# A change to a kernel

A Trainium2 kernel in raw Bass. Each change is traced through the code before it is run; then its result is given, and at the end why.

## The inputs

From the reference program:

~~~python
kernel_name = 'mk_macaron_d4_jaxref_r8_a52e1c'
~~~

The reference program's inputs, by name, type and shape:

~~~text
L0_attn_x: float32 [8, 256, 128]
L0_attn_w_qkv: float32 [128, 384]
L0_attn_w_out: float32 [128, 128]
L0_ffn_wqkv: float32 [2, 128, 1536]
L0_ffn_q_scale: float32 [2, 64]
L0_ffn_k_scale: float32 [2, 64]
L0_ffn_wo: float32 [2, 512, 128]
L0_ffn_ln_g: float32 [2, 128]
L0_ffn_ln_b: float32 [2, 128]
L0_ffn_w1: float32 [2, 128, 682]
L0_ffn_b1: float32 [2, 682]
L0_ffn_w2: float32 [2, 341, 128]
L0_ffn_b2: float32 [2, 128]
L1_attn_w_qkv: float32 [128, 384]
L1_attn_b_qkv: float32 [384]
L1_attn_w_out: float32 [128, 128]
L1_attn_b_out: float32 [128]
L1_ffn_W_fc: float32 [512, 128]
L1_ffn_W_proj: float32 [128, 512]
L2_attn_random_phases: float32 [128]
L2_attn_W_mag: float32 [128, 128]
L2_attn_b_mag: float32 [128]
L2_attn_W_q: float32 [128, 128]
L2_attn_b_q: float32 [128]
L2_attn_ln_g: float32 [512]
L2_attn_ln_b: float32 [512]
L2_attn_W1: float32 [256, 512]
L2_attn_b1: float32 [256]
L2_attn_W2: float32 [128, 256]
L2_attn_b2: float32 [128]
L2_ffn_W: float32 [128, 128]
L2_ffn_b: float32 [128]
L2_ffn_V_r: float32 [128, 32]
L2_ffn_C: float32 [128, 32]
L3_attn_gamma: float32 [128]
L3_attn_w_qkva: float32 [384, 128]
L3_ffn_ln1_g: float32 [128]
L3_ffn_ln1_b: float32 [128]
L3_ffn_ln2_g: float32 [128]
L3_ffn_ln2_b: float32 [128]
L3_ffn_mha_wq: float32 [2, 128, 16, 8]
L3_ffn_mha_bq: float32 [2, 16, 8]
L3_ffn_mha_wk: float32 [2, 128, 16, 8]
L3_ffn_mha_bk: float32 [2, 16, 8]
L3_ffn_mha_wv: float32 [2, 128, 16, 8]
L3_ffn_mha_bv: float32 [2, 16, 8]
L3_ffn_mha_wo: float32 [2, 16, 8, 128]
L3_ffn_mha_bo: float32 [2, 128]
L3_ffn_mha_rw: float32 [128, 2]
L3_ffn_mha_rb: float32 [2]
L3_ffn_ffn_rw: float32 [128, 8]
L3_ffn_ffn_rb: float32 [8]
L3_ffn_fw1: float32 [8, 128, 256]
L3_ffn_fw2: float32 [8, 256, 128]
~~~

## The kernel

This version passes the check below. Parts that the changes do not touch are left out, as marked.

~~~python
from contextlib import ExitStack
import numpy as np
import concourse.bass as bass
from concourse import mybir
F32 = mybir.dt.float32
BF16 = mybir.dt.bfloat16
U32 = mybir.dt.uint32
ALU = mybir.AluOpType
ACT = mybir.ActivationFunctionType
AXX = mybir.AxisListType.X
P = 128
BATCH, SEQ = 8, 256
TOKENS = BATCH * SEQ
CHUNK = 512
NCHUNK = TOKENS // CHUNK
PER = CHUNK // SEQ
# ... lines 17 to 64 left out
        self.sem, self.base = sem, base
# ... lines 66 to 69 left out
        self.eng, self.sem, self.n = eng, sem, 0
    def did(self, inst):
        inst.then_inc(self.sem, 1)
        self.n += 1
    def wait_ge(self):
        self.eng.wait_ge(self.sem, self.n)
# ... lines 76 to 85 left out
def seqs(ap, n=PER):
    return ap.rearrange("p (b s) -> p b s", b=n)
def table(ap, n=PER):
# ... lines 89 to 91 left out
class Kern:
    def __init__(self, nc, ctx, ins, out):
# ... lines 94 to 104 left out
        self.probs = self.sbuf("probs", [P, 16 * BATCH])
# ... lines 106 to 135 left out
    def C(self, name):
# ... lines 137 to 146 left out
    def sig(self, name, per):
        return self.k.flag(name, per)
    def wait_ge(self, eng, flag, n):
        if n > 0:
            eng.wait_ge(flag.sem, flag.at(n))
# ... lines 152 to 159 left out
    def sync(self, eng):
        pass
class Norm(Stage):
    def __init__(self, k, src, dst, eps, sq, sd, scale=None, shift=None):
        super().__init__(k, "norm")
        self.src, self.dst, self.eps, self.sq, self.sd, self.scale, self.shift = src, dst, eps, sq, sd, scale, shift
        self.centered, self.squared, self.summed = self.sig("centered", NCHUNK), self.sig("squared", NCHUNK), self.sig("summed", NCHUNK)
        self.logged, self.inverted = self.sig("logged", NCHUNK), self.sig("inverted", NCHUNK)
        self.done = self.sig("done", NCHUNK)
    def sig(self, name, per):
        return self.k.flag(f"norm_{name}", per)
    def wait_done(self, eng, c):
        self.wait_ge(eng, self.done, c + 1)
    def tensor(self, eng, src_ready=None):
        k, ps = self.k, self.k.ps
        for c in range(NCHUNK + 1):
            if c < NCHUNK:
                if src_ready is not None:
                    src_ready(eng, c)
                k.mm(ps[:, 2 * c, :], k.K("center"), self.src[:, chunk(c)]).then_inc(self.centered.sem, 1)
            if c > 0:
                self.wait_ge(eng, self.squared, c)
                k.mm(ps[:, 2 * c - 1, :], k.K("mean"), self.sq[:, chunk(c - 1)]).then_inc(self.summed.sem, 1)
    def scalar(self, eng):
        k, ps, S = self.k, self.k.ps, self.k.nc.scalar
        S.preload_act_table_set("natural_log_exp_and_others")
        for c in range(NCHUNK + 1):
            if c < NCHUNK:
                self.wait_ge(eng, self.centered, c + 1)
                S.activation(self.sq[:, chunk(c)], ps[:, 2 * c, :], ACT.Square).then_inc(self.squared.sem, 1)
            if c > 0:
                sd = self.sd[:, chunk(c - 1)]
                self.wait_ge(eng, self.summed, c)
                S.activation(sd, ps[:, 2 * c - 1, :], ACT.Ln, bias=k.C(self.eps)).then_inc(self.logged.sem, 1)
                self.wait_ge(eng, self.logged, c)
                S.activation(sd, sd, ACT.Exp, scale=-0.5).then_inc(self.inverted.sem, 1)
    def vector(self, eng, ch):
        k, ps, V = self.k, self.k.ps, self.k.nc.vector
        for c in range(NCHUNK):
            self.wait_ge(eng, self.inverted, c + 1)
            d = self.dst[:, chunk(c)]
            if self.scale is None:
                h = V.tensor_tensor(d, ps[:, 2 * c, :], self.sd[:, chunk(c)], ALU.mult)
            else:
                ch.did(V.scalar_tensor_tensor(d, ps[:, 2 * c, :], k.C(self.scale), self.sd[:, chunk(c)], ALU.mult, ALU.mult))
                ch.wait_ge()
                h = V.tensor_scalar(d, d, k.C(self.shift), None, ALU.add)
            h.then_inc(self.done.sem, 1)
def shift_scalar(S, src, dst, cs):
    return S.activation(dst[0:64, cs], src[0:64, cs], ACT.Copy)
def shift_vector(V, src, dst, cs):
    dv, sv = seqs(dst[64:P, cs]), seqs(src[64:P, cs])
    V.memset(dv[:, :, 0:1], 0.0)
    return V.tensor_copy(dv[:, :, 1:SEQ], sv[:, :, 0:SEQ - 1])
class L0Norm(Stage):
    def __init__(self, k):
        super().__init__(k, "l0_norm")
        self.norm = Norm(k, k.X, k.X0, "eps5", self.arena.take(TOKENS), self.arena.take(TOKENS))
    def tensor(self, eng, ch):
        self.norm.tensor(eng)
    def scalar(self, eng, ch):
        self.norm.scalar(eng)
    def vector(self, eng, ch):
        self.norm.vector(eng, ch)
class L0Attend(Stage):
    GROUPS, BLOCKS, TILES = 2 * BATCH, 8, 4
    def __init__(self, k, l):
        super().__init__(k, "l0_attend")
        a = self.arena
        self.l, self.w = l, f"L0f{l}"
        self.H = [a.take(CHUNK) for _ in range(2)]
        self.tabs = [a.take(2 * SEQ).rearrange("p (t s) -> p t s", t=2) for _ in range(4)]
        self.y = [a.take(self.BLOCKS * CHUNK).rearrange("p (i s) -> p i s", i=self.BLOCKS) for _ in range(2)]
        self.prod = [a.take(2 * CHUNK).rearrange("p (t s) -> p t s", t=2) for _ in range(3)]
        self.sq = [a.take(CHUNK) for _ in range(self.BLOCKS)]
        self.sums = self.sq[2]
        self.va = [a.take(3 * INNER).rearrange("p (x c) -> p x c", x=3) for _ in range(3)]
        self.prob = [a.take(4 * SEQ).rearrange("p (j t s) -> p j t s", j=4, t=2) for _ in range(2)]
        self.probT = [a.take(2 * SEQ).rearrange("p (j t s) -> p j t s", j=2, t=2) for _ in range(4)]
        self.oT = [a.take(4 * SEQ).rearrange("p (j s) -> p j s", j=4) for _ in range(2)]
        self.rn = [a.take(64).rearrange("p (x m) -> p x m", x=4) for _ in range(2)]
        self.mx, self.negm, self.total, self.rinv = ([a.take(8) for _ in range(2)] for _ in range(4))
        C, N, G = NCHUNK, self.BLOCKS * NCHUNK, self.GROUPS
# ... lines 243 to 249 stand in the diff
        self.exped, self.inverted, self.scaled, self.turned, self.turn_copied = (
            self.sig(n, 2 * G) for n in ("exped", "inverted", "scaled", "turned", "turn_copied"))
        self.summed, self.added = self.sig("summed", BATCH), self.sig("added", BATCH)
    def steps(self):
        for G in range(-4, self.GROUPS + 3):
            yield G, G // 4 + 1, G % 4
    def batch_at(self, G):
        return (G - 4) // 2 if G >= 4 and G % 2 == 0 else None
    def live(self, G):
        return 0 <= G < self.GROUPS
    def project(self, eng, c, i):
        k, n = self.k, self.BLOCKS * c + i
        if i == 0:
            self.wait_ge(eng, self.low_shifted, c + 1)
            self.wait_ge(eng, self.high_shifted, c + 1)
        if i < 2:
            self.wait_ge(eng, self.v_copied, self.TILES * c - 1 + i)
        else:
            self.wait_ge(eng, self.squared, n - 1)
            self.wait_ge(eng, self.rotated, n - 1)
        k.mm(k.ps[:, 4 + i % 2, :], k.wp(self.w, "qkv")[:, i * P:(i + 1) * P], self.H[c % 2]).then_inc(self.projected.sem, 1)
    def value(self, eng, c, m):
        k, at = self.k, m * P
        if m < 2:
            self.wait_ge(eng, self.squared, self.BLOCKS * c + 7 + m)
            self.wait_ge(eng, self.rotated, self.BLOCKS * c + 7 + m)
        else:
            self.wait_ge(eng, self.v_copied, self.TILES * c + m - 1)
        k.mm(k.ps[:, 4 + m % 2, :], self.H[c % 2][:, at:at + P], k.wp(self.w, "qkv")[:, 2 * INNER:3 * INNER]).then_inc(self.valued.sem, 1)
    def norm_sums(self, eng, c):
        k = self.k
        self.wait_ge(eng, self.squared, self.BLOCKS * (c + 1))
        self.wait_ge(eng, self.normed, 4 * c)
        for half in range(2):
            for m in range(4):
                o = k.mm(k.ps[32 * m:32 * m + 32, 7, :], k.K("headsum"), self.sq[2 * m + half], start=half == 0, stop=half == 1)
        o.then_inc(self.norm_summed.sem, 1)
    def score(self, eng, G):
        k, ps, mm = self.k, self.k.ps, self.k.mm
        b, g, at = G // 2, G % 2, G // 2 % PER * SEQ
        y = self.y[b // PER % 2]
        self.wait_ge(eng, self.placed, self.BLOCKS * (b // PER) + 4)
        self.wait_ge(eng, self.normed, G + 1)
        self.wait_ge(eng, self.exped, 2 * G)
        for j in range(4):
            mm(ps[:, j, 0:SEQ], k.ident_b[:], k.local, stop=False)
        for half in range(2):
            for j in range(4):
                rows = slice(32 * j, 32 * j + 32)
                mm(ps[:, j, 0:P], y[rows, 2 * g + half, at:at + P], y[rows, 4 + 2 * g + half, at:at + P], start=False, stop=half == 1)
        for half in range(2):
            for w in range(2):
                q0 = at + P + w * WINDOW
                for j in range(4):
                    rows = slice(32 * j, 32 * j + 32)
                    o = mm(ps[w * WINDOW:(w + 1) * WINDOW, j, P:SEQ], y[rows, 2 * g + half, q0:q0 + WINDOW], self.keys(y[rows, 4 + 2 * g + half, at:at + SEQ], w),
                           start=False, stop=half == 1)
        o.then_inc(self.scored.sem, 1)
    def keys(self, y, w):
        parts = y.rearrange("p (x s) -> p x s", s=WINDOW)
        return parts[:, 2:4] if w else parts[:, 2:0:-1]
    def turn(self, eng, q):
        k, G, p = self.k, q // 2, q % 2
        self.wait_ge(eng, self.scaled, q + 1)
        if p:
            self.wait_ge(eng, self.turn_copied, q)
        else:
            self.wait_ge(eng, self.o_copied, G)
        self.wait_ge(eng, self.added, (G - 1) // 2)
        for j in range(2):
            for t in range(2):
                o = k.nc.tensor.transpose(k.ps[:, 6, (2 * j + t) * P:(2 * j + t + 1) * P], self.prob[G % 2][:, 2 * p + j, t, :], k.K("ident"))
        o.then_inc(self.turned.sem, 1)
    def weigh(self, eng, G):
# ... lines 324 to 330 stand in the diff
            for x, (t, s0, n) in enumerate(((0, 0, P), (1, 0, WINDOW), (1, WINDOW, WINDOW))):
                for j in range(2):
                    h, at = 4 * g + 2 * p + j, p * SEQ + t * P + s0
                    o = mm(k.ps[L0_DIM * j:L0_DIM * (j + 1), 6, at:at + n], va[:, x, h * L0_DIM:(h + 1) * L0_DIM], pt[:, j, t, s0:s0 + n])
        o.then_inc(self.weighed.sem, 1)
    def sum_heads(self, eng, b):
        k = self.k
        self.wait_ge(eng, self.o_copied, min(2 * b + 3, self.GROUPS))
        for j in range(4):
            o = k.mm(k.ps[:, 6, 0:SEQ], k.wp(self.w, "wo")[:, j * P:(j + 1) * P], self.oT[b % 2][:, j, :], start=j == 0, stop=j == 3)
        o.then_inc(self.summed.sem, 1)
    def tensor(self, eng, ch):
        k, ps = self.k, self.k.ps
        if self.r < DEPTH:
            eng.wait_ge(k.loaded[self.w], 16)
        for G, c, r in self.steps():
            ahead = c < NCHUNK
            if self.live(G):
                self.score(eng, G)
            if self.batch_at(G) is not None:
                self.sum_heads(eng, self.batch_at(G))
            if r == 2 and ahead:
                self.norm_sums(eng, c)
            if ahead and r < 2:
                self.piece(eng, c, r, 0)
            if self.live(G - 1):
                self.turn(eng, 2 * G - 2)
            if ahead:
                self.piece(eng, c, r, r < 2)
            if ahead and r == 2:
                self.wait_ge(eng, self.norm_copied, c + 1)
                for x in range(4):
                    o = k.nc.tensor.transpose(ps[:, 7, x * P:(x + 1) * P], self.sums[:, x * P:(x + 1) * P], k.K("ident"))
                o.then_inc(self.columned.sem, 1)
            if ahead and r == 3:
                self.spread_norms(eng, c, 0)
            if self.live(G - 1):
                self.turn(eng, 2 * G - 1)
            if ahead:
                self.piece(eng, c, r, 2 if r < 2 else 1)
            if ahead and r == 3:
                self.spread_norms(eng, c, 1)
            if self.live(G - 1):
                self.weigh(eng, G - 1)
            if ahead and r < 2:
                self.piece(eng, c, r, 3)
    def spread_norms(self, eng, c, b):
        k = self.k
        self.wait_ge(eng, self.widened, PER * c + b + 1)
        self.wait_ge(eng, self.normed, 2 * (PER * c + b))
        for g in range(2):
            for t in range(2):
                at, wide = g * SEQ + t * P, (2 * t + g) * P
                o = k.nc.tensor.transpose(k.ps[:, 7, at:at + P], self.sq[b][:, wide:wide + P], k.K("ident"))
        o.then_inc(self.spread.sem, 1)
    def piece(self, eng, c, r, n):
        if r < 2:
            self.project(eng, c, 4 * r + n)
        else:
            self.value(eng, c, 2 * (r - 2) + n)
    def exps(self, eng, G, p):
        k, S = self.k, self.k.nc.scalar
        b, g = G // 2, G % 2
        rn = self.rn[b // PER % 2]
        if p == 0:
            self.wait_ge(eng, self.topped, G + 1)
        self.wait_ge(eng, self.turned, 2 * (G - 2) + p + 1)
        for j in (2 * p, 2 * p + 1):
            for t in range(2):
                at = 2 * j + t
                o = S.activation(self.prob[G % 2][:, j, t, :], k.ps[:, j, t * P:(t + 1) * P], ACT.Exp, bias=self.negm[G % 2][:, at:at + 1],
                                 scale=rn[:, 2 * (b % PER) + t, 4 * g + j:4 * g + j + 1], accum_out=self.total[G % 2][:, at:at + 1])
        o.then_inc(self.exped.sem, 1)
    def square(self, eng, c, i):
        n = self.BLOCKS * c + i
        self.wait_ge(eng, self.projected, n + 1)
        self.wait_ge(eng, self.norm_summed, c)
        self.wait_ge(eng, self.spread, PER * c)
        self.k.nc.scalar.activation(self.sq[i], self.k.ps[:, 4 + i % 2, :], ACT.Square).then_inc(self.squared.sem, 1)
    def shift_low(self, eng, c):
        self.wait_ge(eng, self.valued, self.TILES * (c - 1))
        shift_scalar(self.k.nc.scalar, self.k.X0[:, chunk(c)], self.H[c % 2], slice(0, CHUNK)).then_inc(self.low_shifted.sem, 1)
    def scalar(self, eng, ch):
        k, ps, S = self.k, self.k.ps, self.k.nc.scalar
        self.shift_low(eng, 0)
        for G, c, r in self.steps():
            ahead = c < NCHUNK
            if ahead and r == 2:
# ... lines 419 to 422 left out
            if ahead and r < 2:
# ... lines 424 to 427 left out
            if ahead and r == 2:
                self.wait_ge(eng, self.columned, c + 1)
                rows = ps[:, 7, :].rearrange("p (x m d) -> p x m d", x=4, m=4)[:, :, :, 0:4]
                S.activation(self.rn[c % 2].rearrange("p x (m d) -> p x m d", m=4), rows, ACT.Sqrt, bias=k.C("zero")).then_inc(self.rooted.sem, 1)
# ... lines 432 to 436 left out
            if ahead and r < 2:
# ... lines 438 to 441 left out
    def rotate(self, eng, c, i):
# ... lines 443 to 446 left out
        x = self.k.ps[:, 4 + i % 2, :].rearrange("p (b s) -> p b s", b=PER).unsqueeze(1).to_broadcast([P, 2, PER, SEQ])
        tab = self.tabs[2 * (i // 4) + i % 2].unsqueeze(2).to_broadcast([P, 2, PER, SEQ])
        self.k.nc.vector.tensor_tensor(self.prod[n % 3].rearrange("p t (b s) -> p t b s", b=PER), x, tab, ALU.mult).then_inc(self.rotated.sem, 1)
    def value_copy(self, eng, c, m):
        b = PER * c + m // 2
        self.wait_ge(eng, self.valued, self.TILES * c + m + 1)
        self.wait_ge(eng, self.weighed, 2 * (b - 2))
        self.k.nc.vector.tensor_copy(self.va[b % 3][:, 2 * (m % 2), :], self.k.ps[:, 4 + m % 2, :]).then_inc(self.v_copied.sem, 1)
# ... lines 455 to 462 left out
    def shift_high(self, eng, c):
        self.wait_ge(eng, self.valued, self.TILES * (c - 1))
# ... lines 465 to 468 left out
    def vector(self, eng, ch):
        k, ps, V, l = self.k, self.k.ps, self.k.nc.vector, self.l
        self.shift_high(eng, 0)
        for x, name in enumerate("qk"):
            cos, sin = k.K(f"cos_{name}"), k.K(f"sin_{name}")
            for half in range(2):
                tab, col = self.tabs[2 * x + half], k.C(f"L0_{name}s{l}_{half}")
                V.tensor_scalar(tab[:, 0, :], cos, col, None, ALU.mult)
                t = V.tensor_scalar(tab[:, 1, :], sin, col, -1.0 if half else 1.0, ALU.mult, ALU.mult)
        ch.did(t)
        ch.wait_ge()
        for G, c, r in self.steps():
            ahead = c < NCHUNK
            if self.live(G):
                b, g = G // 2, G % 2
                rq = self.rn[b // PER % 2][:, 2 * (b % PER):2 * (b % PER) + 2, 4 * g:4 * g + 4].rearrange("p t j -> p j t")
                self.wait_ge(eng, self.scored, G + 1)
                ch.did(V.tensor_reduce(self.mx[G % 2], ps[:, 0:4, 0:SEQ].rearrange("p j (t s) -> p j t s", t=2), AXX, ALU.max))
                ch.wait_ge()
                V.scalar_tensor_tensor(self.negm[G % 2].rearrange("p (j t) -> p j t", t=2), self.mx[G % 2].rearrange("p (j t) -> p j t", t=2), -1.0, rq,
                                       ALU.mult, ALU.mult).then_inc(self.topped.sem, 1)
            b = self.batch_at(G)
            if b is not None:
                bs = slice(b * SEQ, (b + 1) * SEQ)
                self.wait_ge(eng, self.summed, b + 1)
                V.tensor_tensor(k.X0[:, bs], k.X0[:, bs], ps[:, 6, 0:SEQ], ALU.add).then_inc(self.added.sem, 1)
            if ahead and r < 2:
                self.read_piece(eng, c, r, 0)
            if self.live(G - 1):
                self.turn_copy(eng, 2 * G - 2)
            if ahead:
                self.read_piece(eng, c, r, r < 2)
            if self.live(G):
                self.invert(eng, ch, 2 * G)
            if ahead and r == 3:
                self.norm_keys(eng, c, 0)
            if self.live(G - 1):
                self.turn_copy(eng, 2 * G - 1)
            if ahead:
                self.read_piece(eng, c, r, 2 if r < 2 else 1)
            if self.live(G):
                self.invert(eng, ch, 2 * G + 1)
            if ahead and r < 2:
                self.read_piece(eng, c, r, 3)
            if ahead and r == 3:
                self.norm_keys(eng, c, 1)
            if ahead and r == 2:
                rn = self.rn[c % 2].rearrange("p x m -> p (x m)")
                self.wait_ge(eng, self.rooted, c + 1)
                ch.did(V.tensor_scalar(rn, rn, 1e-12, None, ALU.max))
                ch.wait_ge()
                V.reciprocal(rn, rn).then_inc(self.rn_ready.sem, 1)
            if r == 3 and c + 1 < NCHUNK:
                self.shift_high(eng, c + 1)
        self.wait_ge(eng, self.rn_ready, NCHUNK)
    def norm_keys(self, eng, c, b):
        for g in range(2):
            kb = self.y[c % 2][:, 4 + 2 * g:6 + 2 * g, b * SEQ:(b + 1) * SEQ]
            self.wait_ge(eng, self.spread, PER * c + b + 1)
            self.wait_ge(eng, self.placed, self.BLOCKS * (c + 1))
            sp = self.k.ps[:, 7, g * SEQ:(g + 1) * SEQ].unsqueeze(1).to_broadcast([P, 2, SEQ])
            self.k.nc.vector.tensor_tensor(kb, kb, sp, ALU.mult).then_inc(self.normed.sem, 1)
    def read_piece(self, eng, c, r, n):
        if r < 2:
            self.rotate(eng, c, 4 * r + n)
        else:
            self.value_copy(eng, c, 2 * (r - 2) + n)
    def place(self, eng, z):
        G, c, i = self.k.nc.gpsimd, z // 4, 2 * (z % 4)
        first, second = self.prod[(2 * z) % 3], self.prod[(2 * z + 1) % 3]
        y = self.y[c % 2]
        self.wait_ge(eng, self.rotated, 2 * z + 2)
        self.wait_ge(eng, self.scored, 4 * (c - 1))
        G.tensor_tensor(y[:, i, :], first[:, 0, :], second[:, 1, :], ALU.add).then_inc(self.placed.sem, 1)
        G.tensor_tensor(y[:, i + 1, :], second[:, 0, :], first[:, 1, :], ALU.add).then_inc(self.placed.sem, 1)
    def scale(self, eng, q):
        G, p = q // 2, q % 2
        pr = self.prob[G % 2][:, 2 * p:2 * p + 2].rearrange("p j t s -> p (j t) s")
        rinv = self.rinv[G % 2][:, 4 * p:4 * p + 4].unsqueeze(2).to_broadcast([P, 4, P])
        self.wait_ge(eng, self.inverted, q + 1)
        self.k.nc.gpsimd.tensor_tensor(pr, pr, rinv, ALU.mult).then_inc(self.scaled.sem, 1)
    def widen(self, eng, c, b):
        self.wait_ge(eng, self.rn_ready, c + 1)
        self.wait_ge(eng, self.norm_summed, c + 1)
# ... lines 553 to 566 stand in the diff
            if ahead and r == 3:
                self.widen(eng, c, 0)
                self.widen(eng, c, 1)
            if ahead and r < 2:
                self.place(eng, 4 * c + 2 * r)
            if self.live(G):
                self.scale(eng, 2 * G)
            if ahead and r < 2:
# ... lines 575 to 582 stand in the diff
        a = self.arena
        self.l, self.w, self.last = l, f"L0f{l}", last
        self.H2, self.N2 = a.take(TOKENS), a.take(TOKENS)
        self.norm = Norm(k, self.H2, self.N2, "eps5", a.take(TOKENS), a.take(TOKENS), f"L0_lg{l}", f"L0_lb{l}")
        self.g = [a.take(CHUNK) for _ in range(2)]
        self.hh = [a.take(3 * CHUNK) for _ in range(2)]
        self.low_shifted, self.high_shifted = self.sig("low_shifted", NCHUNK), self.sig("high_shifted", NCHUNK)
        self.up, self.gelued, self.gated = (self.sig(n, 3 * NCHUNK) for n in ("up", "gelued", "gated"))
        self.down, self.added = self.sig("down", NCHUNK), self.sig("added", NCHUNK)
    def tensor(self, eng, ch):
        k, ps, mm = self.k, self.k.ps, self.k.mm
        w1, w2 = k.wp(self.w, "w1"), k.wp(self.w, "w2")
        def src_ready(eng, c):
            self.wait_ge(eng, self.low_shifted, c + 1)
            self.wait_ge(eng, self.high_shifted, c + 1)
        self.norm.tensor(eng, src_ready)
        for c in range(NCHUNK):
            for j, (at, n) in enumerate(HID_BLOCKS):
                a = 2 * (j % 2)
                u = 3 * c + j
                if j == 0:
                    self.norm.wait_done(eng, max(c, 1))
                self.wait_ge(eng, self.gated, (u, u - 2, u - 1)[j])
                mm(ps[0:n, a, :], w1[:, at:at + n], self.N2[:, chunk(c)])
                mm(ps[0:n, a + 1, :], w1[:, HID + at:HID + at + n], self.N2[:, chunk(c)]).then_inc(self.up.sem, 1)
            ob = 4 + c % 2
            self.wait_ge(eng, self.gated, 3 * (c + 1))
            if c < 2:
                self.norm.wait_done(eng, 2)
            self.wait_ge(eng, self.added, c - 1)
            for j, (at, n) in enumerate(HID_BLOCKS):
                m = mm(ps[:, ob, :], w2[0:n, j * P:(j + 1) * P], self.hh[c % 2][0:n, j * CHUNK:(j + 1) * CHUNK], start=j == 0, stop=j == 2)
            m.then_inc(self.down.sem, 1)
    def scalar(self, eng, ch):
        k, ps, S = self.k, self.k.ps, self.k.nc.scalar
        for c in range(NCHUNK):
            shift_scalar(S, k.X0, self.H2, chunk(c)).then_inc(self.low_shifted.sem, 1)
        self.norm.scalar(eng)
        for c in range(NCHUNK):
            for j, (at, n) in enumerate(HID_BLOCKS):
                u = 3 * c + j
                self.wait_ge(eng, self.up, u + 1)
                self.wait_ge(eng, self.gated, (u, u - 2, u - 1)[j])
                S.activation(self.g[j % 2][0:n, :], ps[0:n, 2 * (j % 2) + 1, :], ACT.Gelu,
                             bias=k.C(f"L0_b1{self.l}_{3 + j}")[0:n, :]).then_inc(self.gelued.sem, 1)
    def vector(self, eng, ch):
        k, ps, V = self.k, self.k.ps, self.k.nc.vector
        for c in range(NCHUNK):
            shift_vector(V, k.X0, self.H2, chunk(c)).then_inc(self.high_shifted.sem, 1)
        self.norm.vector(eng, ch)
        for c in range(NCHUNK):
            cs = chunk(c)
            self.wait_ge(eng, self.down, c - 1)
            for j, (at, n) in enumerate(HID_BLOCKS):
                self.wait_ge(eng, self.gelued, 3 * c + j + 1)
                V.scalar_tensor_tensor(self.hh[c % 2][0:n, j * CHUNK:(j + 1) * CHUNK], ps[0:n, 2 * (j % 2), :],
                                       k.C(f"L0_b1{self.l}_{j}")[0:n, :], self.g[j % 2][0:n, :], ALU.add, ALU.mult).then_inc(self.gated.sem, 1)
            self.wait_ge(eng, self.down, c + 1)
            x = V.scalar_tensor_tensor(k.X0[:, cs], ps[:, 4 + c % 2, :], k.C(f"L0_b2{self.l}"), k.X0[:, cs], ALU.add, ALU.add)
            x.then_inc(self.added.sem, 1)
            if self.last:
                self.wait_ge(eng, self.added, c + 1)
                V.scalar_tensor_tensor(k.X[:, cs], k.X0[:, cs], 0.5, k.X[:, cs], ALU.mult, ALU.add)
class L0Scan(Stage):
    def __init__(self, k):
        super().__init__(k, "l0_scan")
        a = self.arena
        self.h = a.take(TOKENS)
        self.norm = Norm(k, k.X, self.h, "eps5", a.take(TOKENS), a.take(TOKENS))
        self.fold = a.take(8 * P)
        self.k1, self.kv, self.cum, self.t2, self.keep = (a.take(TOKENS) for _ in range(5))
        self.folded, self.fold_copied = self.sig("folded", 1), self.sig("fold_copied", 1)
        self.projected, self.copied = self.sig("projected", 3 * NCHUNK), self.sig("copied", 2 * NCHUNK)
        self.keyed, self.added = self.sig("keyed", 2 * NCHUNK), self.sig("added", NCHUNK)
        self.weighed, self.out, self.done = self.sig("weighed", 2 * NCHUNK), self.sig("out", NCHUNK), self.sig("done", NCHUNK)
    def tensor(self, eng, ch):
        k, ps, mm = self.k, self.k.ps, self.k.mm
        self.norm.tensor(eng)
        if self.r == 0:
            eng.wait_ge(k.loaded["L0a"], 16)
# ... lines 663 to 696 left out
    def vector(self, eng, ch):
# ... lines 698 to 701 left out
        ch.did(V.memset(seqs(self.keep, BATCH)[:, :, 0:1], 0.0))
# ... lines 703 to 781 left out
class SmallHeads(Stage):
    PAIRS, QUADS, LAG = HEADS // 2, HEADS // 4, 25
    STACKS, ROWS = STACKS, KD * len(SLOTS)
    def __init__(self, k, name, group, tag, members, causal):
        super().__init__(k, name)
        a = self.arena
        self.group, self.tag, self.members, self.units, self.causal = group, tag, members, BATCH * members, causal
# ... lines 789 to 797 left out
        self.va = [a.take(2 * HEADS * 3 * (KD + 1)).rearrange("p (n d) -> p n d", n=2 * HEADS) for _ in range(3)]
# ... lines 799 to 809 left out
        U, H = self.units, HEADS
        self.cleared, self.opened = self.sig("cleared", 1), self.sig("opened", 1)
        self.projected, self.biased, self.low = (self.sig(n, U) for n in ("projected", "biased", "low"))
        self.valued, self.v_copied = self.sig("valued", U), self.sig("v_copied", U)
# ... lines 814 to 819 left out
        self.summed, self.added = self.sig("summed", BATCH), self.sig("added", BATCH)
# ... lines 821 to 841 left out
    def heads_tensor(self, eng):
        k_, ps, mm, T, U = self.k, self.k.ps, self.k.mm, self.k.nc.tensor, self.units
        for s, k, i in self.steps():
# ... lines 845 to 847 left out
            if i == 0 and self.is_unit(u):
                self.wait_ge(eng, self.biased, u)
                self.wait_ge(eng, self.v_copied, k)
# ... lines 851 to 855 left out
                for y, name in enumerate(("wq", "wk")):
                    o = mm(ps[:, 7, y * SEQ:(y + 1) * SEQ], k_.wp(self.group, name)[:, ms], self.h[:, bs])
                o.then_inc(self.projected.sem, 1)
            u = k - 1
            if i == 3 and self.is_unit(u):
# ... lines 861 to 864 left out
                for t in range(2):
                    o = mm(ps[0:PARTS * HEADS, 7, t * P:(t + 1) * P], self.mx_parts[u % 2][:, 2 * t:2 * t + 2].rearrange("p e a g -> p (e a g)"), k_.ident_b[:])
                o.then_inc(self.mx_turned.sem, 1)
            u = k - 3
            if i == 5 and self.is_unit(u):
                self.wait_ge(eng, self.raw_copied, u + 1)
                self.wait_ge(eng, self.mx_copied, min(k, U))
                self.wait_ge(eng, self.v_copied, min(k, U))
                self.wait_out(eng, k - 4)
                for t in range(2):
                    for c in range(2):
                        o = T.transpose(ps[:, 7, (2 * t + c) * P:(2 * t + c + 1) * P], self.raw[:, c * SEQ + t * P:c * SEQ + (t + 1) * P], k_.K("ident"))
                o.then_inc(self.turned.sem, 1)
            if i == 7 and self.is_unit(k):
# ... lines 879 to 882 left out
                for t in range(2):
                    o = mm(ps[:, 7, t * P:(t + 1) * P], self.h[:, b0 + t * P:b0 + (t + 1) * P], k_.wp(self.group, "wv")[:, ms])
                o.then_inc(self.valued.sem, 1)
            if i == 9 and self.is_unit(u):
                self.wait_ge(eng, self.scaled, u + 1)
                self.wait_ge(eng, self.v_copied, min(k + 1, U))
                for t in range(2):
                    o = T.transpose(ps[:, 7, t * P:(t + 1) * P], self.ctx[:, t * P:(t + 1) * P], k_.K("ident"))
# ... lines 891 to 919 left out
            if w is not None:
# ... lines 921 to 924 left out
                if x == 0:
                    self.wait_ge(eng, self.v_copied, u + 1)
                    self.wait_ge(eng, self.raw_copied, u)
                c, j = x // 2, x % 2
                for t, (st, cnt, at) in enumerate(((0, SEQ, 0), (SEQ - self.n1, self.n1, SEQ))):
                    for f in range(4):
                        h = 4 * x + f
                        v = self.va[u % 3][:, t * HEADS + h, (KD + 1) * (1 - j):(KD + 1) * (3 - j)]
# ... lines 933 to 935 left out
    def heads_scalar(self, eng):
        k_, ps, S = self.k, self.k.ps, self.k.nc.scalar
        for s, k, i in self.steps():
# ... lines 939 to 941 left out
            if i == 0 and self.is_unit(u):
                self.wait_ge(eng, self.projected, u + 1)
                self.wait_ge(eng, self.low, u - 1)
                for y, name in enumerate("qk"):
                    o = S.activation(self.qk[u % 2][:, y, :], ps[:, 7, y * SEQ:(y + 1) * SEQ], ACT.Identity, bias=k_.C(f"{name}{self.tag}_{u % self.members}"))
# ... lines 947 to 954 left out
            if i == 7 and self.is_unit(k):
# ... lines 956 to 960 left out
                self.values_scalar(k).then_inc(self.v_copied.sem, 1)
# ... lines 962 to 1004 left out
    def heads_gpsimd(self, eng, ch):
        G, U = self.k.nc.gpsimd, self.units
# ... lines 1007 to 1042 left out
    def sync(self, eng):
        U = self.units
        for k in range(-2, U + 1):
            u = k - 1
            if self.is_unit(u):
                st, stacked = self.q[u % self.STACKS], self.mx_stacked[u % self.STACKS]
                self.wait_ge(eng, self.mx_copied, u + 1)
                for e in range(2):
                    row, at = 64 * e + self.ROWS, e * PARTS * self.PAIRS
                    eng.dma_start(st[row:row + PARTS], self.mx_rows[u % 2][at:at + PARTS * self.PAIRS, :]).then_inc(stacked.sem, 16)
            u = k + 2
            if self.is_unit(u):
                i, turn = u % self.STACKS, u // self.STACKS
                scratch, out, stacked = self.k.scratch[i], self.parts_out[i], self.stacked[i]
                self.wait_ge(eng, self.low, u + 1)
                if turn:
                    eng.wait_ge(stacked.sem, stacked.at(16 * self.loads * turn))
                eng.dma_start(scratch[0:2 * PARTS].rearrange("a p s -> p a s"), self.parts).then_inc(out.sem, 16)
                eng.wait_ge(out.sem, out.at(16 * (turn + 1)))
                if u == 2:
                    self.last_norm.wait_done(eng, 3)
                    self.wait_prepared(eng)
                if u == 0 and self.r == 0:
                    eng.wait_ge(self.k.minus_stored, 16 * self.STACKS)
                self.wait_ge(eng, self.shifted, self.PAIRS * (u - 3))
                rows = scratch.rearrange("a (r e g) s -> e (a r) (g s)", g=self.PAIRS, e=2)
                to = self.stacks[i].rearrange("p x g s -> p x (g s)")
                for slot, n, apart in RUNS:
                    for e in range(2):
                        row = 64 * e + KD * slot
                        pair = rows[e, 0:2 * apart].rearrange("(x r) c -> r x c", x=2)
                        eng.dma_start(to[row:row + n], pair[0:n]).then_inc(stacked.sem, 16)
# ... lines 1075 to 1084 left out
    def clear_values(self, eng, ch):
        G = self.k.nc.gpsimd
        for v in self.va:
            ch.did(G.memset(v, 0.0))
        ch.wait_ge()
        for v in self.va:
# ... lines 1091 to 1094 left out
class L1Attend(SmallHeads):
# ... lines 1096 to 1115 left out
    def values_scalar(self, u):
        return self.k.nc.scalar.activation(self.va[u % 3][:, :, KD + 1:2 * KD + 1], self.k.ps[:, 7, 0:2 * P].rearrange("p (n d) -> p n d", d=KD), ACT.Copy)
    def context_scalar(self, eng, u):
        self.wait_ge(eng, self.summed, u - 1)
        self.k.nc.scalar.activation(self.ctxT[u % 2], self.k.ps[:, 7, 0:SEQ], ACT.Identity, bias=self.k.C("vL1_0")).then_inc(self.ctx_copied.sem, 1)
    def out_tensor(self, b):
        self.k.mm(self.k.ps[:, 7, 0:SEQ], self.k.wp("L1a", "wo"), self.ctxT[b % 2]).then_inc(self.summed.sem, 1)
    def out_vector(self, b):
        X = self.k.X[:, b * SEQ:(b + 1) * SEQ]
        self.k.nc.vector.scalar_tensor_tensor(X, self.k.ps[:, 7, 0:SEQ], self.k.C("L1_bo"), X, ALU.add, ALU.add).then_inc(self.added.sem, 1)
class L2Ffn(Stage):
# ... lines 1127 to 1146 left out
    def scalar(self, eng, ch):
        k, ps, S = self.k, self.k.ps, self.k.nc.scalar
        ch.did(S.mul(self.half_b, k.C("L2_b"), 0.5))
# ... lines 1150 to 1168 left out
class L2Attend(Stage):
    def __init__(self, k):
# ... lines 1171 to 1182 left out
        N = NCHUNK
        self.biased_sum, self.bias_ready, self.w1_ready = self.sig("biased_sum", 1), self.sig("bias_ready", 1), self.sig("w1_ready", 1)
        self.reduced, self.sined = self.sig("reduced", 2 * (N + 1)), self.sig("sined", 2 * (N + 1))
        (self.projected, self.sigmoided, self.biased, self.accumulated, self.am_rooted, self.weighted, self.retrieved, self.mean_sum, self.meaned,
         self.summed, self.rooted, self.inverted, self.spread, self.normalized, self.down, self.added) = (self.sig(x, N) for x in (
             "projected", "sigmoided", "biased", "accumulated", "am_rooted", "weighted", "retrieved", "mean_sum", "meaned",
             "summed", "rooted", "inverted", "spread", "normalized", "down", "added"))
# ... lines 1190 to 1198 left out
    def tensor(self, eng, ch):
# ... lines 1200 to 1204 left out
        for o in range(2):
            for i in range(4):
                m = mm(ps[:, 7, o:o + 1], k.wp("L2", "w1T")[:, i * FF + o * P:i * FF + (o + 1) * P], k.C(f"L2_lb{i}"), start=i == 0, stop=i == 3)
        m.then_inc(self.biased_sum.sem, 1)
        self.project(eng, 0)
        for n in range(NCHUNK + 1):
# ... lines 1211 to 1223 left out
            self.wait_ge(eng, self.rooted, c)
# ... lines 1225 to 1247 left out
    def scalar(self, eng, ch):
# ... lines 1249 to 1255 left out
        for n in range(NCHUNK + 1):
            c = n - 1
            ctx = self.ctxb[c % 2]
            if n < NCHUNK:
                self.wait_ge(eng, self.projected, n + 1)
                self.wait_ge(eng, self.accumulated, n)
                S.activation(self.mag, ps[:, 0, :], ACT.Sigmoid, bias=k.C("bmag")).then_inc(self.sigmoided.sem, 1)
# ... lines 1263 to 1266 left out
            if n < NCHUNK:
                self.wait_ge(eng, self.accumulated, n + 1)
                S.activation(self.am, self.am, ACT.Sqrt, bias=k.C("eps8")).then_inc(self.am_rooted.sem, 1)
            if c >= 0:
# ... lines 1271 to 1276 left out
                S.activation(self.dev[0:4, :], ps[0:4, 3, 0:P], ACT.Sqrt, bias=k.C("eps5")[0:4, :], scale=0.25).then_inc(self.rooted.sem, 1)
# ... lines 1278 to 1285 left out
    def vector(self, eng, ch):
# ... lines 1287 to 1309 left out
        ch.did(V.tensor_scalar(self.phi, k.K("pos"), k.C("ph"), None, ALU.mult))
# ... lines 1311 to 1316 left out
        for i in range(4):
            m = V.tensor_scalar(self.w1[:, i, :], k.wp("L2", "w1T")[:, i * FF:(i + 1) * FF], k.C(f"L2_lg{i}"), None, ALU.mult)
        m.then_inc(self.w1_ready.sem, 1)
        self.wait_ge(eng, self.biased_sum, 1)
        for o in range(2):
            m = TT(self.bias1[:, o:o + 1], ps[:, 7, o:o + 1], k.C(f"L2_b1_{o}"), ALU.add)
        m.then_inc(self.bias_ready.sem, 1)
        self.wait_ge(eng, self.sined, 2)
        for n in range(NCHUNK + 1):
# ... lines 1326 to 1328 left out
            if live:
                self.wait_ge(eng, self.projected, n + 1)
                V.tensor_scalar(self.pq, ps[:, 1, :], k.C("bq"), None, ALU.add).then_inc(self.biased.sem, 1)
# ... lines 1332 to 1354 left out
            if c >= 0:
                self.wait_ge(eng, self.rooted, c + 1)
# ... lines 1357 to 1375 left out
            if c >= 0:
                self.wait_ge(eng, self.down, c + 1)
                V.scalar_tensor_tensor(self.total, ps[:, 6, :], k.C("L2_b2"), oc, ALU.add, ALU.add).then_inc(self.added.sem, 1)
# ... lines 1379 to 1389 left out
class L3Scan(Stage):
    def __init__(self, k):
# ... lines 1392 to 1397 left out
        N = NCHUNK
        (self.squared, self.summed, self.rooted, self.scaled, self.projected, self.gated, self.copied, self.opened, self.held) = (self.sig(x, N) for x in (
            "squared", "summed", "rooted", "scaled", "projected", "gated", "copied", "opened", "held"))
    def tensor(self, eng, ch):
# ... lines 1402 to 1404 left out
        for c in range(NCHUNK):
            b = 3 * (c % 2)
            self.wait_ge(eng, self.squared, c + 1)
            self.wait_ge(eng, self.rooted, c)
# ... lines 1409 to 1415 left out
    def scalar(self, eng, ch):
        k, ps, S = self.k, self.k.ps, self.k.nc.scalar
        self.norm.scalar(eng)
        for c in range(NCHUNK):
# ... lines 1420 to 1423 left out
            S.activation(self.sd[:, cs], ps[:, 7, :], ACT.Sqrt, scale=float(P), bias=k.C("zero")).then_inc(self.rooted.sem, 1)
# ... lines 1425 to 1427 left out
    def vector(self, eng, ch):
# ... lines 1429 to 1431 left out
        ch.did(V.tensor_scalar(self.wg, k.wp("L3a", "qkvaT"), k.C("gamma"), float(np.float32(np.sqrt(P))), ALU.mult, ALU.mult))
        self.norm.vector(eng, ch)
        for c in range(NCHUNK):
            cs = chunk(c)
            h, sd = self.h[:, cs], self.sd[:, cs]
            self.wait_ge(eng, self.rooted, c + 1)
# ... lines 1438 to 1453 left out
class Router:
# ... lines 1455 to 1457 left out
    def tensor(self, eng):
# ... lines 1459 to 1462 left out
        for i in range(self.e):
            m = k.mm(k.ps[:, 7, i * BATCH:(i + 1) * BATCH], self.rep[:, i, :], self.mean)
# ... lines 1465 to 1468 left out
    def vector(self, eng, ch):
# ... lines 1470 to 1473 left out
        ch.did(V.tensor_reduce(self.mean, seqs(self.n, BATCH), AXX, ALU.add))
# ... lines 1475 to 1478 left out
        ch.did(V.tensor_tensor(v, k.ps[:, 7, 0:e * BATCH].rearrange("p (e b) -> p b e", e=e),
                               k.wp("L3m", "rb")[:, self.lo:self.lo + e].unsqueeze(1).to_broadcast([P, BATCH, e]), ALU.add))
# ... lines 1481 to 1483 left out
        V.tensor_tensor(v, v, mx.unsqueeze(2).to_broadcast([P, BATCH, e]), ALU.subtract).then_inc(self.shifted.sem, 1)
# ... lines 1485 to 1489 left out
        ch.did(V.tensor_tensor(v, v, mx.unsqueeze(2).to_broadcast([P, BATCH, e]), ALU.mult))
        ch.wait_ge()
class L3Attend(SmallHeads):
    def __init__(self, k):
# ... lines 1494 to 1499 left out
        mean, small, self.bop = (a.take(BATCH) for _ in range(3))
        self.bvp = a.take(M * BATCH)
        self.mp = k.probs[:, 0:M * BATCH]
# ... lines 1503 to 1522 left out
    def vector(self, eng, ch):
# ... lines 1524 to 1529 left out
        ch.did(V.tensor_scalar(self.bop, mpv[:, :, 0:1].rearrange("p b e -> p (b e)"), k.C("bo0"), None, ALU.mult))
        ch.wait_ge()
        V.scalar_tensor_tensor(self.bop, mpv[:, :, 1:2].rearrange("p b e -> p (b e)"), k.C("bo1"), self.bop, ALU.mult, ALU.add)
        for m in range(M_EXPERTS):
            o = V.tensor_scalar(self.bvp.rearrange("p (b e) -> p b e", e=M_EXPERTS)[:, :, m:m + 1], mpv[:, :, m:m + 1], k.C(f"vL3_{m}"), None, ALU.mult)
# ... lines 1535 to 1540 left out
    def values_scalar(self, u):
        return self.k.nc.scalar.activation(self.va[u % 3][:, :, KD + 1:2 * KD + 1], self.k.ps[:, 7, 0:2 * P].rearrange("p (n d) -> p n d", d=KD),
# ... lines 1543 to 1554 left out
class L3Experts(Stage):
    def __init__(self, k):
# ... lines 1557 to 1562 left out
        mean, self.small = (a.take(BATCH) for _ in range(2))
        self.ep = k.probs[:, 0:EXPERTS * BATCH]
        self.router = Router(self, self.n2, M_EXPERTS, EXPERTS, self.ep, rep, mean, self.small)
        self.gt, self.eq = (a.take(BATCH * EXPERTS * EXPERTS).rearrange("p (b e f) -> p b e f", b=BATCH, e=EXPERTS) for _ in range(2))
        self.rank, self.pick = a.take(BATCH * EXPERTS), a.take(BATCH * EXPERTS)
        self.rowf, self.gates = a.take(TOP_K * BATCH), a.take(TOP_K * BATCH)
        self.row_no = a.take(TOP_K * BATCH).bitcast(U32)
        self.chosen = [a.take(EXPERT_N) for _ in range(TOP_K * BATCH)]
        self.hb = [a.take(2 * SEQ) for _ in range(3)]
        N = TOP_K * BATCH
        self.rows_ready = self.sig("rows_ready", 1)
        self.up, self.gelued, self.gated, self.down = (self.sig(x, N) for x in ("up", "gelued", "gated", "down"))
        self.added = self.sig("added", BATCH)
        self.arrived = [k.flag(f"expert_arrived{n}", 16) for n in range(N)]
    def tensor(self, eng, ch):
# ... lines 1578 to 1581 left out
        N = TOP_K * BATCH
# ... lines 1583 to 1599 left out
    def scalar(self, eng, ch):
# ... lines 1601 to 1603 left out
        for n in range(TOP_K * BATCH):
# ... lines 1605 to 1607 left out
    def vector(self, eng, ch):
        k, ps, V = self.k, self.k.ps, self.k.nc.vector
        E, N = EXPERTS, TOP_K * BATCH
# ... lines 1611 to 1616 left out
        for b in range(BATCH):
# ... lines 1618 to 1634 left out
        ch.did(TT(pv, pv, self.small.unsqueeze(2).to_broadcast([P, BATCH, E]), ALU.mult))
        ch.wait_ge()
        pick = self.pick.rearrange("p (b e) -> p b e", e=E)
        for x in range(TOP_K):
            for what, result in ((k.K("expert_row").unsqueeze(1).to_broadcast([P, BATCH, E]), self.rowf), (pv, self.gates)):
                ch.did(V.scalar_tensor_tensor(pick, rv, float(x), what, ALU.is_equal, ALU.mult))
                ch.wait_ge()
                ch.did(V.tensor_reduce(result[:, x * BATCH:(x + 1) * BATCH], pick, AXX, ALU.add))
                ch.wait_ge()
        ch.did(V.tensor_scalar(self.rowf, self.rowf, k.C("partition"), None, ALU.add))
        ch.wait_ge()
        V.tensor_copy(self.row_no, self.rowf).then_inc(self.rows_ready.sem, 1)
        for n in range(N + 2):
            if n < N:
                b, x = n // TOP_K, n % TOP_K
                self.wait_ge(eng, self.gelued, n + 1)
                V.tensor_scalar(self.hb[n % 3], self.hb[n % 3], self.gates[:, x * BATCH + b:x * BATCH + b + 1], None, ALU.mult).then_inc(self.gated.sem, 1)
# ... lines 1652 to 1659 left out
    def gpsimd(self, eng, ch):
        G = self.k.nc.gpsimd
        self.wait_ge(eng, self.rows_ready, 1)
        for n in range(TOP_K * BATCH):
            b, x = n // TOP_K, n % TOP_K
            rows = self.row_no[:, x * BATCH + b:x * BATCH + b + 1]
# ... lines 1666 to 1873 left out
def kernel(**inputs):
# ... lines 1875 to 1882 left out
    return r.results[0]["out"].T.reshape(BATCH, SEQ, P)
~~~

## The check

Each version is built for the chip and then run in the instruction-level simulator with its race detector on. The run must end, and the outputs must be finite and agree with the reference within bounds. A version can fail by a data race, a semaphore race, a deadlock, NaN or inf, wrong values, a read of memory that it has not written, or a refusal by the build. The simulator fills memory that was never written with NaN and refuses most reads of bytes that still belong to an earlier tile. The race detector takes semaphore waits and drains, with what follows from them, as order. Queue order serves between TensorE's matmuls and transposes, except in the row-tile case below; on another engine it does not order a compute instruction's write after an earlier compute instruction's read, whatever the distance. It also counts as data races, when nothing orders them, two engines on one PSUM bank and 32-partition quadrant, reads included; two matmuls from different row tiles of one tiling mode into one bank and quadrant; and two Pool instructions in which different Q7 cores both read or both write the same 16 partitions, the cores being counted from each operand's start partition. A wait on an engine's compute instruction covers its earlier compute instructions. Most reads of SBUF or PSUM bytes last written under another tensor's name are refused, padding included.

## Change 1, to the kernel above

~~~diff
--- before.py
+++ after.py
@@ -243,7 +243,7 @@
         self.low_shifted, self.high_shifted = self.sig("low_shifted", C), self.sig("high_shifted", C)
         self.projected, self.squared, self.rotated, self.placed = (self.sig(n, N) for n in ("projected", "squared", "rotated", "placed"))
         self.norm_summed, self.norm_copied, self.columned = (self.sig(n, C) for n in ("norm_summed", "norm_copied", "columned"))
-        self.rooted, self.rn_ready, self.mixed = (self.sig(n, k_) for n, k_ in (("rooted", C), ("rn_ready", C), ("mixed", BATCH)))
+        self.rooted, self.rn_ready, self.mixed = (self.sig(n, k_) for n, k_ in (("rooted", C), ("rn_ready", C), ("mixed", 32 * BATCH)))
         self.widened, self.spread, self.normed = self.sig("widened", BATCH), self.sig("spread", BATCH), self.sig("normed", G)
         self.valued, self.v_copied = self.sig("valued", self.TILES * C), self.sig("v_copied", self.TILES * C)
         self.scored, self.topped, self.weighed, self.o_copied = (self.sig(n, G) for n in ("scored", "topped", "weighed", "o_copied"))
@@ -324,7 +324,7 @@
         k, mm = self.k, self.k.mm
         b, g = G // 2, G % 2
         self.wait_ge(eng, self.turn_copied, 2 * G + 2)
-        self.wait_ge(eng, self.mixed, b + 1)
+        self.wait_ge(eng, self.mixed, 32 * (b + 1))
         va = self.va[b % 3]
         for p in range(2):
             pt = self.probT[(2 * G + p) % 4]
@@ -553,14 +553,12 @@
         wide = self.sq[b].rearrange("p (t h d) -> p t h d", t=2, d=32)
         rk = self.rn[c % 2][:, 2 * b:2 * b + 2, 8:16].unsqueeze(3).to_broadcast([P, 2, 8, 32])
         self.k.nc.gpsimd.tensor_copy(wide, rk).then_inc(self.widened.sem, 1)
-    def mix(self, eng, ch, c, m):
-        b = PER * c + m
-        va = self.va[b % 3]
-        self.wait_ge(eng, self.v_copied, self.TILES * c + 2 * m + 2)
-        ch.did(self.k.nc.gpsimd.tensor_copy(va[0:64, 1, :], va[0:64, 2, :]))
-        ch.wait_ge()
-        self.k.nc.gpsimd.tensor_copy(va[64:P, 1, :], va[64:P, 0, :]).then_inc(self.mixed.sem, 1)
-        self.wait_ge(eng, self.mixed, b + 1)
+    def sync(self, eng):
+        for b in range(BATCH):
+            va = self.va[b % 3]
+            self.wait_ge(eng, self.v_copied, 2 * b + 2)
+            eng.dma_start(va[0:64, 1, :], va[0:64, 2, :]).then_inc(self.mixed.sem, 16)
+            eng.dma_start(va[64:P, 1, :], va[64:P, 0, :]).then_inc(self.mixed.sem, 16)
     def gpsimd(self, eng, ch):
         for G, c, r in self.steps():
             ahead = c < NCHUNK
@@ -575,8 +573,6 @@
                 self.place(eng, 4 * c + 2 * r + 1)
             if self.live(G):
                 self.scale(eng, 2 * G + 1)
-            if ahead and r >= 2:
-                self.mix(eng, ch, c, r - 2)
 class L0Glu(Stage):
     def __init__(self, k, l, last):
         super().__init__(k, "l0_glu")
~~~

### Trace

1. The diff by hunk.
 - Hunk 1: the flag `mixed` grows from `BATCH` = 8 to `32 * BATCH` = 256 increments per stage.
 - Hunk 2: `weigh` on TensorE waits for `32 * (b + 1)` in place of `b + 1`.
 - Hunk 3: `mix` (two Pool copies into `va[b % 3][:, 1, :]`, with its waits) goes. A `sync` method comes in: per batch one wait on `v_copied` and two SP DMAs, 64 partitions each, each adding 16 to `mixed`.
 - Hunk 4: the call of `mix` goes from the Pool loop.

2. Hunk 1, the count. Eight batches times two DMAs times 16 is 256, which equals `32 * BATCH`. The last wait, at b = 7, is for 32 * 8 = 256. The base of a later use of the flag therefore moves by the right amount, so far as `flag.at(n)` is an offset on `base`; the flag's own code is left out.

3. Operands of the DMAs. `eng.dma_start(va[0:64, 1, :], va[0:64, 2, :])` reads slot x = 2 and writes slot x = 1 on partitions 0 to 63. The second reads x = 0 and writes x = 1 on 64 to 127. Both sides are SBUF with the same dtype, dim 0 is the partition, and the last dim is a contiguous run of INNER. There is no cast, so SP is legal as an issuer. Source and destination do not overlap, and the two destinations are disjoint. Legal.

4. Are the sources written before the read? `value_copy` for (c, m) writes `va[b % 3][:, 2 * (m % 2), :]` and increments `v_copied` by 1. Batch b has m%2 = 0 and 1, and so is complete at `v_copied` = 2b+2: 2 at b = 0, 8 at b = 3, 16 at b = 7. The SP wait is `self.wait_ge(eng, self.v_copied, 2 * b + 2)`. The old wait, 4c + 2m + 2 with b = 2c + m, is the same number. Closed.

5. Can the DMA write land on a slot that TensorE still reads? At b = 3 it reuses `va[0]`. Both value copies of b = 3 wait for `self.wait_ge(eng, self.weighed, 2 * (b - 2))` = 2, which is `weigh(1)`, the last reader of batch 0. `v_copied` = 8 follows that. At b = 7 the wait is 10, that is G = 9, the last group of batch 4, which shares slot 1. The write-after-read closes, and no cycle arises: `weighed` = 2 needs only batch 0's DMAs, which need only `v_copied` = 2.

6. The Pool loop without `mix`. Which orders went with it? `turn` waits on `scaled`, `score` on `placed` and on `normed` (whose `norm_keys` waits for `placed` 8(c+1)), and `spread_norms` on `widened`. `scale` reads `rinv` and writes `prob`; TensorE's `turn` waits for it, and `exps` two groups later waits on `turned`, before the `inverted` chain rewrites `rinv`. `widen` reads `rn`, and its consumer waits `widened`. These printed consumers carry their own waits. `rotate`'s wait on `prod` and `invert`'s lines are left out.

7. Does SP reach this stage at the right time? The base class has `def sync(self, eng): pass`, so the new method has the signature that is called, and it starts with a wait on `v_copied` of the present use. How stages follow each other is left out.

8. Now `mixed` as a DMA semaphore. SP's trips by hand:
 - b = 0: wait `v_copied` ≥ 2, issue D0a and D0b.
 - b = 1: wait `v_copied` ≥ 4, issue D1a and D1b.
 - b = 2: wait `v_copied` ≥ 6, and so on.

 No line in the loop waits on `mixed`. TensorE waits for 32 at `weigh(0)` and `weigh(1)`, for 64 at G = 2 and 3, up to 256.
 Question: can D1a or D1b add to `mixed` before D0a and D0b have both added all 16?

9. When is `v_copied` ≥ 4 reached relative to `weigh(0)`? `steps` starts at G = -4 with c = 0, r = 0. At G = -2 (r = 2) `read_piece` copies tiles 0 and 1; at G = -1 (r = 3) tiles 2 and 3. So `v_copied` = 4 is reached in step G = -1. `weigh(0)` is issued at G = 1, through `self.weigh(eng, G - 1)`. None of those four copies waits on a weighing: `2 * (b - 2)` is negative for b = 0 and zero for b = 1. Nothing therefore holds D1a and D1b back until TensorE has passed its wait for 32.

10. Does anything else order D0 before D1? The `valued` matmuls for tiles 2 and 3 wait on `v_copied` and their copies on `valued`, and the chain behind these on `squared`, `rotated` and `projected`, none of which depends on `mixed`. The same SP queue does not serve: the Trainium skill's page on DMA says that completion is not FIFO per issuing engine, and that with two DMAs in flight on one semaphore a wait for the earlier total can be filled by the later DMA's early engine completions. It asks for one semaphore per in-flight slot.

11. By numbers: D0a 16, D0b 10, D1a 6 makes 32, and `weigh(0)` would read `va[0][64:128, 1, :]` with part of D0b still out. HWDGE makes this sharper: a DMA using k < 16 rings has 16 - k posted at once. With 64 partitions k is 16, so the increments come from rings that finish independently.

12. Does a later batch behave alike? For b = 3 the issue needs `v_copied` ≥ 8, hence `weighed` ≥ 2, hence the wait for 32 passed. That bounds D3 against the first wait, but D1 and D2 stay free against it; D2's copies need only `weighed` ≥ 0. For b = 4 its copies wait `weighed` ≥ 4, which covers D1 but leaves D2 and D3 possible together. The overlap is structural and not limited to the first trip.

13. The two DMAs of one batch sharing the semaphore would be sound alone, since 32 needs both in full. The fault is the wait for 32(b+1) while the increments of b+1 and b+2 may already be arriving. At b = 7 the wait for 256 is exact.

14. Finding. Deadlock closes by step 5, stale sources by step 4, operands by step 3. What stays open is that TensorE's wait on `mixed` can be met by different increments, with no ordering line between one batch's DMAs and the next's. A data race on `va[:, 1, :]` is a consequence of the same wait not identifying its producer; the first thing a detector of semaphore order meets is the ambiguous wait on `mixed`. The forecast is a semaphore race, at the first batches of the first L0 attention.

Verdict before the run: it fails with a semaphore race (chance of passing: 7 in 100).

### Result

The version failed with a semaphore race.

~~~text
SemaphoreRace: PE (I-924) waits for semaphore $138 mixed >= 32, which can be met by SP (I-73) (incremented it to 16), SP (I-74) (incremented it to 32) and also by SP (I-76) (incremented it to 48), SP (I-77) (incremented it to 64): on hardware the wait may pass after either.
~~~

## Trying a fix

Step 10 found this fault: nothing orders batch 1's DMAs (I-76, I-77, to 48 and 64) after batch 0's (I-73, I-74, to 16 and 32), while PE's I-924 waits for 32. SP has to wait for `32 * b` before it issues batch b.

~~~diff
--- before.py
+++ after.py
@@ -558,4 +558,5 @@
             va = self.va[b % 3]
             self.wait_ge(eng, self.v_copied, 2 * b + 2)
+            self.wait_ge(eng, self.mixed, 32 * b)
             eng.dma_start(va[0:64, 1, :], va[0:64, 2, :]).then_inc(self.mixed.sem, 16)
             eng.dma_start(va[64:P, 1, :], va[64:P, 0, :]).then_inc(self.mixed.sem, 16)
~~~

Each batch's increments now follow all those that an earlier wait counted, so no wait for `32 * (b + 1)` can be filled early. The total stays 256. SP waits only for DMAs already issued, so no cycle arises. The remaining risk is a fault that the first one hid: an order that Pool's removed waits gave, or a stage handover in left-out lines. Chance of passing: 84 in 100.

The patched version passed the check.

The pass confirms that a wait for `32 * b` before each batch's transfers closes the race in the simulator; it was not run on a chip. The patch cures the fault. Each batch's `value` matmuls are queued ahead of the `weigh` that waits for the previous batch's total, so while the batches share one count, such an order is needed at every batch after the first. It gives up the overlap of different batches' transfers, not the move to DMAs or the overlap of one batch's two transfers.

## Why change 1 failed

The rule that decides the case is the message's: a wait for a total is ambiguous when increments ordered neither after it nor after those it counts can also meet it. The Trainium skill's page on DMA agrees.

Before the change, `mix` was safe by its own lines. One Pool copy per batch added 1 to `mixed`, and `mix` waited for `b + 1` before the next batch's copies. The change removed that wait together with the copies.

A chip could be harmed too, since `weigh` could read slot 1 of `va` before it lands; that page reports stale reads on trn2.

The trace in hindsight. Steps 8 to 11 decided it, and the cause is the true one.

Step 5, "needs only batch 0's DMAs": `weigh` also waits `turn_copied` for `2 * G + 2`, 4 at G = 1.

Step 9, "zero for b = 1": `2 * (b - 2)` is -2 there and 0 at b = 2; both skip the wait.

Step 12, "D1 and D2 stay free against it": batch 2's `value` matmuls are issued at G = 2, behind `weigh(0)`'s wait at G = 1 in TensorE's queue, so only D1 is free. Likewise batch 4's `value` matmuls, at G = 6, stand behind `weigh(4)`'s wait for 96 at G = 5, so at b = 4 D2 is covered as D1 is.

Step 13, "b+1 and b+2 may already be arriving", fails likewise at every even b: the `value` matmuls of batch b + 2 stand at G = 2b + 2, behind `weigh(2 * b)`'s wait at G = 2b + 1, and for b = 6 there is no batch 8. Only b + 1 is free there.

Steps 2, 6 and 7 partly rested on left-out lines; the patched version's pass settles those doubts for the simulator.

To carry over. When copies move from a compute engine to DMAs that share one counted semaphore, check for each wait on a running total that every increment it does not count is ordered after that wait, or after the increments that it counts. Without either order, the total does not say which DMA landed; waiting for each group's full count before the next group is issued is one way to make it.
